# A change to a kernel

A Trainium2 kernel in raw Bass. Each change is traced through the code before it is run; then its result is given, and at the end why.

## The inputs

From the reference program:

~~~python
kernel_name = 'mk_cond_seq_d4_seqx_r4_98c09a'
~~~

The reference program's inputs, by name, type and shape:

~~~text
x: float32 [2, 1024, 256]
cond_1024: float32 [2, 256]
L0_cond_attention_weights: float32 [256, 16]
L0_cond_temperature: float32 [1, 1, 16]
L0_cond_values: float32 [256, 16, 64]
L0_cond_operator: float32 [1024, 256]
L0_cond_ff1: float32 [512, 256]
L0_cond_ff1_bias: float32 [1, 1, 256]
L0_cond_ff2: float32 [256, 256]
L0_cond_ff2_bias: float32 [1, 1, 256]
L0_cond_ln_gamma: float32 [256]
L0_cond_ln_beta: float32 [256]
L1_cond_norm1_w: float32 [256]
L1_cond_film1_w: float32 [256, 512]
L1_cond_film1_b: float32 [512]
L1_cond_q_w: float32 [256, 256]
L1_cond_q_b: float32 [256]
L1_cond_k_w: float32 [256, 256]
L1_cond_k_b: float32 [256]
L1_cond_v_w: float32 [256, 256]
L1_cond_v_b: float32 [256]
L1_cond_proj_w: float32 [256, 256]
L1_cond_proj_b: float32 [256]
L1_cond_norm2_w: float32 [256]
L1_cond_film2_w: float32 [256, 512]
L1_cond_film2_b: float32 [512]
L1_cond_mlp_w1: float32 [256, 1024]
L1_cond_mlp_b1: float32 [1024]
L1_cond_mlp_w2: float32 [1024, 256]
L1_cond_mlp_b2: float32 [256]
L2_cond_ln_g: float32 [256]
L2_cond_ln_b: float32 [256]
L2_cond_Wg: float32 [256, 256]
L2_cond_bg: float32 [256]
L2_cond_Wb: float32 [256, 256]
L2_cond_bb: float32 [256]
L2_cond_Wqkv: float32 [768, 256]
L2_cond_bqkv: float32 [768]
L2_cond_Wp: float32 [256, 256]
L2_cond_bp: float32 [256]
L2_cond_W1: float32 [1024, 256]
L2_cond_b1: float32 [1024]
L2_cond_W2: float32 [256, 1024]
L2_cond_b2: float32 [256]
L3_cond_W_ada: float32 [256, 256]
L3_cond_b_ada: float32 [256]
L3_cond_ln1_g: float32 [256]
L3_cond_ln1_b: float32 [256]
L3_cond_Wqkv: float32 [3072, 256]
L3_cond_qn_g: float32 [64]
L3_cond_qn_b: float32 [64]
L3_cond_kn_g: float32 [64]
L3_cond_kn_b: float32 [64]
L3_cond_Wout: float32 [256, 1024]
L3_cond_mlp_g: float32 [256]
L3_cond_mlp_b: float32 [256]
L3_cond_Wgate: float32 [8, 256]
L3_cond_fc1s: float32 [8, 1024, 256]
L3_cond_b1s: float32 [8, 1024]
L3_cond_fc2s: float32 [8, 256, 1024]
L3_cond_b2s: float32 [8, 256]
~~~

## The kernel

This version passes the check below. Parts that the changes do not touch are left out, as marked.

~~~python
from contextlib import ExitStack
import concourse.bass as bass
from concourse import mybir
F32 = mybir.dt.float32
BF16 = mybir.dt.bfloat16
F32R = mybir.dt.float32r
U32 = mybir.dt.uint32
I32 = mybir.dt.int32
ALU = mybir.AluOpType
ACT = mybir.ActivationFunctionType
AX = mybir.AxisListType
P = 128
B, S, D = 2, 1024, 256
T = B * S // P
TB = S // P
KF = D // P
C = 512
NC = B * S // C
TC = C // P
H = 16
PASSES = ((0, 0), (0, 1), (1, 0))
# ... lines 22 to 27 left out
    def sem(self, name):
        self.held.append(self.nc.alloc_semaphore(name=name))
        return self.held[-1]
# ... lines 31 to 48 left out
    def sem(self, name):
        return self.sems.sem(f"{self.name}_{name}")
# ... lines 51 to 55 left out
        self.g, self.w, self.banks, M = g, w, banks, self.M
# ... lines 57 to 63 left out
        for kf in range(KF):
# ... lines 65 to 88 left out
                dve.tensor_scalar(g["gain"][:, i, k, :], raw[:, i, k, :], 1.0, nw[i][:, k:k + 1],
                                  ALU.add, ALU.mult).then_inc(self.made, 1)
                dve.tensor_copy(g["shift"][:, i, k, :], raw[:, i, KF + k, :]).then_inc(self.made, 1)
# ... lines 92 to 96 left out
        self.g, self.w2, self.w3, self.film, self.banks = g, w2, w3, film, banks
# ... lines 98 to 171 left out
            self.step(dve, dve.tensor_scalar(g["gain2"][:, k, :], gm[:, k, :], self.lg[:, k:k + 1], None, ALU.mult))
            self.step(dve, dve.scalar_tensor_tensor(g["shift2"][:, k, :], gm[:, k, :], self.lb[:, k:k + 1], bt[:, k, :],
                                                    ALU.mult, ALU.add))
# ... lines 175 to 233 left out
def layer0(nc, sems, g, x, w, w1, w2, w3, nt):
    EPS_ATT, EPS_LN = 1e-30, 1e-6
    FT = H * 64 // P
    with Stage(nc, sems, "l0") as s:
# ... lines 238 to 268 left out
        bank = [s.ps(f"bank{i}") for i in range(8)]
# ... lines 270 to 282 left out
        ident = g["ident"]
# ... lines 284 to 309 left out
        NW = 16 * (2 + KF + 1 + 3)
        @block.gpsimd
        def _(pool):
            pool.memset(ident[:, :], 0.0).then_inc(madei, 1)
# ... lines 314 to 335 left out
            def lo_rows(c):
                cc = slice(c * C, (c + 1) * C)
                pool.wait_ge(attr, c + 1)
                pool.tensor_tensor(rhl[32:32 + H, c % 2, :], att[:, cc], rhl[0:H, c % 2, :].bitcast(F32), ALU.subtract).then_inc(los, 1)
# ... lines 340 to 347 left out
            for k in range(KF):
                pool.wait_ge(whi, k + 1)
                pool.tensor_tensor(val[1][:, k, :], val32[:, k, :], val[0][:, k, :].bitcast(F32), ALU.subtract).then_inc(vlo, 1)
            for c in range(NC):
# ... lines 352 to 362 left out
                for j in range(FT):
# ... lines 364 to 366 left out
                    pool.tensor_tensor(ap[1][:, n % 3, :], aT[:, n % 2, :], ap[0][:, n % 3, :].bitcast(F32),
                                       ALU.subtract).then_inc(alo, 1)
                pool.wait_ge(wload, NW)
# ... lines 370 to 376 left out
        def _(act):
            for c in range(NC):
                act.wait_ge(xturned, (c + 1) * KF)
                act.activation(xT[:, 1, c * C:(c + 1) * C], bank[3 + c % 2 * 2][:, :], ACT.Copy).then_inc(xcopied_a, 1)
            act.wait_ge(vload, 16)
            for k in range(KF):
                act.activation(val[0][:, k, :], val32[:, k, :], ACT.Copy).then_inc(whi, 1)
            def csum_hi(c):
# ... lines 385 to 387 left out
                for k in range(KF):
                    act.activation(cp[0][:, k, :], csum[:, k, c * C:(c + 1) * C], ACT.Copy).then_inc(chi, 1)
            act.wait_ge(awl, 32)
            csum_hi(0)
            for b in range(B):
                act.wait_ge(attmax, b + 1)
                for c in range(S // C):
                    act.activation(att[:, b * S + c * C:b * S + (c + 1) * C], scores[b * 2 + c][0:H, :], ACT.Exp,
                                   bias=nbias[:, b:b + 1], scale=temp[:, 0:1]).then_inc(attexp, 1)
                if b == 0:
                    act.wait_ge(sel_m, 2)
                    act.activation(sel[:, :, :], self32, ACT.Copy).then_inc(selr, 1)
            def at_hi(n):
# ... lines 401 to 403 left out
                act.activation(ap[0][:, n % 3, :], aT[:, n % 2, :], ACT.Copy).then_inc(ahi, 1)
            act.wait_ge(rload, 16)
            for h in range(2):
                act.activation(op[0][:, h * FT // 2:(h + 1) * FT // 2, :], op32[:, h * FT // 2:(h + 1) * FT // 2, :],
                               ACT.Copy).then_inc(whi, 1)
            act.wait_ge(wload, NW)
            act.activation(ff1o[0][:, :, :], ff1[:, KF:2 * KF, :], ACT.Copy).then_inc(whi, 1)
            for c in range(NC):
                for j in range(FT):
# ... lines 413 to 416 left out
                    act.activation(rb[:, n % 2, :], bank[n % 2][:, :], ACT.Copy).then_inc(rbc, 1)
# ... lines 418 to 431 left out
                for m in range(KF):
                    act.activation(oT[:, m, :], bank[4 + m][:, :], ACT.Identity, bias=vec[:, m, b:b + 1]).then_inc(opc, 1)
                    act.activation(oTp[0][:, m, :], bank[4 + m][:, :], ACT.Identity, bias=vec[:, m, b:b + 1]).then_inc(opc, 1)
                for m in range(KF):
                    act.wait_ge(f1s, c * KF + m + 1)
                    act.activation(r1[:, m, :], bank[6 + m][:, :], ACT.Relu, bias=b1[:, m:m + 1]).then_inc(f1c, 1)
# ... lines 438 to 440 left out
        def _(pe):
# ... lines 442 to 500 left out
            for c in range(NC):
# ... lines 502 to 521 left out
                if c == 0:
                    pe.wait_ge(wload, NW)
# ... lines 524 to 534 left out
                for m in range(KF):
                    for k in range(KF):
                        for p_, (x, y) in enumerate(PASSES):
                            mm = pe.matmul(bank[6 + m][:, :], ff1o[x][:, k, m * P:(m + 1) * P], oTp[y][:, k, :],
                                           start=False, stop=k == KF - 1 and p_ == 2)
# ... lines 540 to 547 left out
        def _(dve):
# ... lines 549 to 554 left out
            def cumulate(kf, b):
                cc = slice(b * S, (b + 1) * S)
                dve.tensor_tensor_scan(csum[:, kf, cc], xT[:, kf, cc], zero, 0.0, ALU.add, ALU.add).then_inc(cum, 1)
            def csum_lo(c):
                dve.wait_ge(chi, (c + 1) * KF)
                for k in range(KF):
                    dve.tensor_tensor(cp[1][:, k, :], csum[:, k, c * C:(c + 1) * C], cp[0][:, k, :].bitcast(F32),
                                      ALU.subtract).then_inc(clo, 1)
# ... lines 563 to 582 left out
            def rows(c, i):
                w_ = C // PIECES
                cc = slice(c * C + i * w_, c * C + (i + 1) * w_)
                dve.wait_ge(dens, 2 * (c + 1))
                dc = slice(i * w_, (i + 1) * w_)
# ... lines 588 to 603 left out
            dve.tensor_tensor(rhl[32:32 + H, 0, :], att[:, 0:C], rhl[0:H, 0, :].bitcast(F32), ALU.subtract).then_inc(los, 1)
            maxima(1)
            for h in range(2):
                dve.wait_ge(whi, KF + h + 1)
                at = slice(h * FT // 2, (h + 1) * FT // 2)
                dve.tensor_tensor(op[1][:, at, :], op32[:, at, :], op[0][:, at, :].bitcast(F32), ALU.subtract).then_inc(olo, 1)
            dve.wait_ge(whi, KF + 3)
            dve.tensor_tensor(ff1o[1][:, :, :], ff1[:, KF:2 * KF, :], ff1o[0][:, :, :].bitcast(F32), ALU.subtract).then_inc(olo, 1)
            def layernorm_stats(c):
# ... lines 613 to 617 left out
                ts = slice(c * TC, (c + 1) * TC)
                step(dve.tensor_scalar(rstd[:, ts], mv[:, ts, 1], EPS_LN, None, ALU.add))
                dve.reciprocal(rstd[:, ts], rstd[:, ts]).then_inc(stats, 1)
            def layernorm(c):
                dve.wait_ge(rstds, c + 1)
                for tt in range(c * TC, (c + 1) * TC):
                    dve.tensor_scalar(X[:, tt, :], res[:, tt, :], mv[:, tt, 0:1], rstd[:, tt:tt + 1],
                                      ALU.subtract, ALU.mult).then_inc(lnd, 1)
            for c in range(NC):
# ... lines 627 to 656 left out
                for m in range(KF):
                    dve.tensor_tensor(oTp[1][:, m, :], oT[:, m, :], oTp[0][:, m, :].bitcast(F32), ALU.subtract).then_inc(ohi, 1)
# ... lines 659 to 661 left out
                for t in range(TC):
# ... lines 663 to 665 left out
                    to = X if c == NC - 1 else res
                    dve.tensor_tensor(to[:, tt, :], bank[4 + t // 2][:, (t % 2) * D:(t % 2 + 1) * D], res[:, tt, :],
# ... lines 668 to 677 left out
class NormTurn:
    OWN = 0
    def __init__(self, s, X, gain, shift, ident, banks, eps, mean=True, bufs=2, name="norm"):
        self.X, self.gain, self.shift, self.ident, self.banks = X, gain, shift, ident, banks
        self.eps, self.mean, self.bufs = eps, mean, bufs
# ... lines 683 to 685 left out
        self.out = s.sb(f"{name}_out", [P, bufs, KF, C])
        self.chain, self.inverse, self.root = s.sem(f"{name}_chain"), s.sem(f"{name}_inverse"), s.sem(f"{name}_root")
        self.normed, self.turned, self.ready = s.sem(f"{name}_normed"), s.sem(f"{name}_turned"), s.sem(f"{name}_ready")
# ... lines 689 to 695 left out
    def dve_stats(self, dve, c):
        ts = slice(c * TC, (c + 1) * TC)
        for t in range(c * TC, (c + 1) * TC):
            dve.bn_stats(self.st[:, t, :], self.X[:, t, :]).then_inc(self.chain, 1)
        for i, t in enumerate(range(c * TC, (c + 1) * TC)):
# ... lines 701 to 715 left out
    def act_root(self, act, c):
        act.wait_ge(self.inverse, c + 1 - self.OWN)
        ts = slice(c * TC, (c + 1) * TC)
        act.activation(self.rstd[:, ts], self.rstd[:, ts], ACT.Sqrt).then_inc(self.root, 1)
    def dve_norm(self, dve, c):
        dve.wait_ge(self.root, c + 1)
        if c >= 2:
            dve.wait_ge(self.turned, (c - 1) * KF)
        for t in range(TC):
            tt = c * TC + t
            slot = self.slot(c, t)
            if self.mean:
                ins = dve.tensor_scalar(slot, self.X[:, tt, :], self.mv[:, tt, 0:1], self.rstd[:, tt:tt + 1],
                                        ALU.subtract, ALU.mult)
# ... lines 730 to 732 left out
    def pe_turn(self, pe, c):
        pe.wait_ge(self.normed, c + 1)
        if c >= 1:
            pe.wait_ge(self.ready, c * KF)
        for kf in range(KF):
            for t in range(TC):
                mm = pe.transpose(self.banks[kf][:, t * P:(t + 1) * P],
                                  self.slot(c, t)[:, kf * P:(kf + 1) * P], self.ident[:, :])
            mm.then_inc(self.turned, 1)
    def act_scale(self, act, c):
        b = c * C // S
        for kf in range(KF):
            act.wait_ge(self.turned, c * KF + kf + 1)
            act.activation(self.out[:, c % self.bufs, kf, :], self.banks[kf][:, :], ACT.Identity,
                           bias=self.shift[:, kf, b:b + 1], scale=self.gain[:, kf, b:b + 1]).then_inc(self.ready, 1)
    def wait_ready(self, eng, c):
        eng.wait_ge(self.ready, (c + 1) * KF)
class CarriedNorm(NormTurn):
    FIRST, SMALL = slice(0, TC * D), 3840
    def __init__(self, sems, carry, X, eps, mean, name):
        self.X, self.eps, self.mean, self.bufs, self.steps = X, eps, mean, 2, 0
        at = self.SMALL
        self.xnA = carry[:, self.FIRST].rearrange("p (t d) -> p t d", d=D)
        self.st = carry[:, at:at + 6 * T].rearrange("p (t n) -> p t n", n=6)
        self.mv = carry[:, at + 6 * T:at + 8 * T].rearrange("p (t n) -> p t n", n=2)
# ... lines 758 to 768 stand in the diff
    n = ap.shape[-1]
    return ap.rearrange("(a n) -> a n", a=1).broadcast_to([P, n])
def columns(ap):
    return ap.rearrange("(k p) -> p k", p=P)
def layer1_qkv(nc, sems, g, w, norm):
    with Stage(nc, sems, "l1qkv") as s:
        full, vf = s.sb("qk", [P, 2 * KF, C]), s.sb("v", [P, TC, D])
        X = g["X"]
        wq, wk, wv = (g[f"l1_{n}"] for n in ("qw", "kw", "vw"))
        st, mv, rstd = s.sb("l0_st", [P, TC, 6]), s.sb("l0_mv", [P, TC, 2]), s.sb("l0_rstd", [P, TC])
        bq, bk = s.sb("bq", [P, KF]), s.sb("bk", [P, KF])
        bqs = s.sb("bqs", [P, KF])
        bv = s.sb("bv", [P, D])
        bank = [s.ps(f"bank{i}") for i in range(8)]
        nt = norm.attach(s, g["gain"][:, 0], g["shift"][:, 0], g["ident"], bank[0:2])
# ... lines 784 to 796 left out
        def _(act):
            nt.act_scale(act, 0)
# ... lines 799 to 802 left out
            act.activation(bqs[:, :], bq[:, :], ACT.Copy, scale=SC).then_inc(scaled, 1)
            act.wait_ge(scaled, 1)
            def qk(c):
                for n, (bias, sc) in enumerate(((bqs, SC), (bk, 1.0))):
                    for m in range(KF):
# ... lines 808 to 810 left out
                        act.activation(full[:, n * KF + m, :], bank[2 + n * KF + m][:, :], ACT.Identity,
                                       bias=bias[:, m:m + 1], scale=sc).then_inc(qkc, 1)
            for c in range(NC):
                if c >= 1:
                    act.wait_ge(vs, c * 2)
                if c + 1 < NC:
                    nt.act_scale(act, c + 1)
# ... lines 818 to 821 left out
        def _(pe):
            nt.pe_turn(pe, 0)
            for c in range(NC):
# ... lines 825 to 827 left out
                for n, wt in enumerate((wq, wk)):
# ... lines 829 to 845 left out
        def _(dve):
# ... lines 847 to 858 left out
            for i in range(TC):
                dve.scalar_tensor_tensor(X[:, last + i, :], X[:, last + i, :], mv[:, i, 0:1], g["l0_gam"],
                                         ALU.subtract, ALU.mult).then_inc(gained0, 1)
# ... lines 862 to 888 left out
        def _(pool):
            for c in range(NC):
                for i in range(2 * KF):
                    pool.wait_ge(qkh, c * 4 + i + 1)
                    pool.tensor_tensor(qk_part(1, c, i), full[:, i, :], qk_part(0, c, i).bitcast(F32),
                                       ALU.subtract).then_inc(qkl, 1)
                for t in range(TC):
                    tt = c * TC + t
                    pool.wait_ge(vh, tt + 1)
                    pool.tensor_tensor(g["vp"][1][:, tt, :], vf[:, t, :], g["vp"][0][:, tt, :].bitcast(F32),
                                       ALU.subtract).then_inc(vl, 1)
def layer1_attention(nc, sems, g, w, nt):
    with Stage(nc, sems, "l1att") as s:
        X, qp, kp, vp, ident = g["X"], g["qp"], g["kp"], g["vp"], g["ident"]
        wp, bp = s.sb("wp", [P, KF, D]), g["l1_bp"]
# ... lines 904 to 918 left out
        def _(sp):
            sp.dma_start(wp[:, :, :], w["pw"].rearrange("(k p) n -> p k n", p=P)).then_inc(loaded, 16)
# ... lines 921 to 929 left out
        def _(pe):
            use = [0]
            def turn(t):
                pe.wait_ge(exps, t + 1)
                for half in range(2):
                    if use[0] >= 2:
                        pe.wait_ge(emptied, use[0] - 1)
                    for i in range(TC):
                        mm = pe.transpose(ring[use[0] % 2][:, i * P:(i + 1) * P],
                                          prob[:, t % 2, (half * TC + i) * P:(half * TC + i + 1) * P], ident[:, :])
                    mm.then_inc(filled, 1)
                    use[0] += 1
            def mix(gr):
# ... lines 943 to 946 left out
                for m in range(KF):
                    for k in range(TB):
                        for i, (x, y) in enumerate(PASSES):
# ... lines 950 to 952 left out
            def project(gr):
# ... lines 954 to 956 left out
                for half in range(2):
                    pe.wait_ge(emptied, use[0] - 1)
                    for i in range(2):
                        for m in range(KF):
                            tk = half * 2 + i
                            mm = pe.matmul(ring[use[0] % 2][:, i * D:(i + 1) * D], oT[:, m, tk * P:(tk + 1) * P],
                                           wp[:, m, :], start=m == 0, stop=m == KF - 1)
                    mm.then_inc(filled, 1)
                    use[0] += 1
            for t in range(T + 1):
                if t < T:
# ... lines 968 to 970 left out
                    for c in range(S // C):
                        for kf in range(KF):
                            for i, (x, y) in enumerate(PASSES):
# ... lines 974 to 983 left out
        def _(dve):
            use, added = [0], {}
            def empty(t):
                for half in range(2):
                    dve.wait_ge(his, 2 * t + half + 1)
                    dve.tensor_tensor(place(1, t, half), ring[use[0] % 2][:, :].rearrange("p (k q) -> p k q", k=TC),
                                      place(0, t, half).bitcast(F32), ALU.subtract).then_inc(emptied, 1)
# ... lines 991 to 1021 left out
        def _(act):
            def high(t):
                for half in range(2):
# ... lines 1025 to 1028 left out
                    act.activation(place(0, t, half), ring[use % 2][:, :].rearrange("p (k q) -> p k q", k=TC),
                                   ACT.Copy).then_inc(his, 1)
            for t in range(T + 1):
# ... lines 1032 to 1042 left out
                if t >= 1 and t % TC == 0:
# ... lines 1044 to 1046 left out
                    for m in range(KF):
                        act.wait_ge(outs, gr * KF + m + 1)
                        act.activation(oT[:, m, :], ob[m][:, :], ACT.Copy).then_inc(outc, 1)
def layer1_mlp(nc, sems, g, w, w2nd, norm, nxt):
    F = 4 * D // P
    with Stage(nc, sems, "l1mlp") as s:
# ... lines 1053 to 1061 left out
        bank = [s.ps(f"bank{i}") for i in range(8)]
        nt = norm.attach(s, g["gain"][:, 1], g["shift"][:, 1], g["ident"], bank[0:2])
        xbs, ups, upc, yhs, yls, downs, downc, whs, wls, xhs, xls = (s.sem(n) for n in (
# ... lines 1065 to 1074 left out
        def _(sp):
# ... lines 1076 to 1080 left out
            for to, src in ((g["w2qkvT"], w2nd["WqkvT"]), (g["w2pT"], w2nd["WpT"])):
                sp.dma_start(to.rearrange("p (k n) -> p k n", k=KF), src.rearrange("(k p) n -> p k n", p=P)).then_inc(kept, 16)
# ... lines 1083 to 1086 left out
        def _(pool):
            pool.wait_ge(loaded, 32)
            for c in range(NC):
                if c >= 2:
                    pool.wait_ge(downs, (c - 1) * 2)
                for j in range(F):
                    n = c * F + j
                    pool.wait_ge(yhs, n + 1)
                    pool.tensor_tensor(yp[1][:, c % 2, j, :], y[:, n % 4, :], yp[0][:, c % 2, j, :].bitcast(F32),
                                       ALU.subtract).then_inc(yls, 1)
# ... lines 1097 to 1099 left out
        def _(act):
            def high(quads):
                for q in quads:
# ... lines 1103 to 1105 left out
                    act.activation(hi, src, ACT.Copy).then_inc(whs, 1)
# ... lines 1107 to 1111 left out
            for c in range(NC):
# ... lines 1113 to 1115 left out
                for j in range(F):
# ... lines 1117 to 1122 left out
                    act.activation(y[:, n % 4, :], bank[2 + n % 4][:, :], ACT.Gelu, bias=b1[:, j:j + 1]).then_inc(upc, 1)
# ... lines 1124 to 1126 left out
        def _(pe):
            nt.pe_turn(pe, 0)
            def down(c):
                pe.wait_ge(yls, (c + 1) * F)
                pe.wait_ge(wls, 6)
# ... lines 1132 to 1141 left out
            for c in range(NC):
# ... lines 1143 to 1145 left out
                for j in range(F):
                    n = c * F + j
                    if n == 0 or n == F // 2:
                        pe.wait_ge(first_lo if n == 0 else wls, 2)
# ... lines 1150 to 1161 left out
        def _(dve):
            def split(c):
# ... lines 1164 to 1168 left out
                for kf in range(KF):
                    dve.wait_ge(xhs, c * KF + kf + 1)
                    dve.tensor_tensor(xp[1][:, c % 2, kf, :], nt.out[:, c % 2, kf, :], xp[0][:, c % 2, kf, :].bitcast(F32),
                                      ALU.subtract).then_inc(xls, 1)
# ... lines 1173 to 1178 left out
            def low(quads, made):
                for q in quads:
                    src, hi, lo = quarters[q]
                    dve.wait_ge(whs, q + 1)
                    dve.tensor_tensor(lo, src, hi.bitcast(F32), ALU.subtract).then_inc(made, 1)
# ... lines 1184 to 1206 left out
            dve.wait_ge(nt.turned, 3 * KF)
            nxt.dve_norm(dve, 0)
            residual(NC - 1)
def load_head_part(sp, tiles, parts, n, part, hd, loaded):
    (K, Q), (q, k) = tiles, parts
    p_, c = divmod(part, 2)
    r = slice(c * hd, (c + 1) * hd)
    sp.dma_start(Q[r, p_, :].bitcast(F32), q[p_, n, :, :]).then_inc(loaded, 16)
    sp.dma_start(K[r, p_, :].bitcast(F32), k[p_, n, :, c * C:(c + 1) * C]).then_inc(loaded, 16)
class Heads:
# ... lines 1217 to 1220 left out
        self.V, self.out, self.ident, self.hd, self.vscale = V, out, ident, hd, vscale
# ... lines 1222 to 1260 left out
        for sem, value in self.pending:
# ... lines 1262 to 1276 left out
    def pe_program(self, pe):
# ... lines 1278 to 1289 left out
        def turn(g):
# ... lines 1291 to 1293 left out
            for kk in range(TB):
                for half in range(2):
# ... lines 1296 to 1298 left out
                    if kk == TB - 1:
                        mm.then_inc(self.turned, 1)
# ... lines 1301 to 1320 left out
    def empty(self, eng, g, half):
        n, t = divmod(g, TB)
        eng.wait_ge(self.turned, 2 * g + half + 1)
        if t == 0:
            self.need(eng, self.outs, n - 1)
        at = t * P + half * P // 2
# ... lines 1327 to 1330 left out
        else:
            eng.activation(dst, src, ACT.Copy).then_inc(self.emptied_a, 1)
# ... lines 1333 to 1347 left out
    def act_program(self, act):
        def ocopy(n):
            act.wait_ge(self.outs, n + 1)
            self.need(act, self.stored[n % 2], 32 * (n // 2))
            act.activation(self.osb[:, n % 2, :], self.ob[n % 2][:, :], ACT.Copy).then_inc(self.ocopied, 1)
# ... lines 1353 to 1381 left out
class NarrowPairs:
# ... lines 1383 to 1390 left out
    def __init__(self, s, parts, V, out, ident, hd, vscale, tiles, pending, later):
# ... lines 1392 to 1400 left out
        self.shift = s.sb("shift", [P, 4 * TB])
# ... lines 1402 to 1406 left out
        (self.constants, self.staged, self.rowsums, self.maxes, self.high, self.split, self.turned, self.shifted,
# ... lines 1408 to 1410 left out
        self.q, self.k = parts
# ... lines 1412 to 1422 left out
    def sp_program(self, sp):
# ... lines 1424 to 1437 left out
        def place_shift(m):
            u = m % self.SLOTS
            sp.wait_ge(self.turned, m + 1)
            for h in range(2):
                for q in range(4):
                    r, row = 32 * q + h * 2 * TB, 64 * h + self.SPLIT
                    sp.dma_start(self.Q[u][row:row + 2, :].bitcast(F32).rearrange("a (t q w) -> a t q w", t=TB, q=4)[:, :, q, :],
                                 self.shift[r:r + 2 * TB, :]).then_inc(self.shifted, 16)
        self.last_store(sp)
        for sem, value in self.pending:
# ... lines 1448 to 1534 left out
    def dve_program(self, dve):
        for m in self.TURNS:
            for k in range(TB):
# ... lines 1538 to 1540 left out
                if not self.there(mr):
                    continue
# ... lines 1543 to 1547 left out
                if tr == TB - 1:
                    dve.wait_ge(self.maxes, 2 * TB * (mr + 1))
                    self.need(dve, self.turned, mr)
                    nm = self.nm[:, mr % 2, :].rearrange("p (h t) -> p h t", h=2)
                    parts = self.parts_nm[:, :].rearrange("p (h a t) -> p h a t", h=2, a=2)
                    dve.tensor_copy(parts[:, :, 0, :], nm).then_inc(self.high, 1)
                    dve.wait_ge(self.high, mr + 1)
                    dve.tensor_tensor(parts[:, :, 1, :], nm, parts[:, :, 0, :].bitcast(F32), ALU.subtract).then_inc(self.split, 1)
                    dve.wait_ge(self.split, mr + 1)
                    self.need(dve, self.shifted, 8 * 16 * mr)
                    dve.transpose(self.shift[:, :], self.parts_nm[:, :].bitcast(F32)).then_inc(self.turned, 1)
# ... lines 1559 to 1571 left out
    def act_program(self, act):
        def ocopy(m):
            act.wait_ge(self.mixed, TB * (m + 1))
            self.need(act, self.stored[m % 2], 16 * self.STORES * (m // 2))
            act.activation(self.osb[:, m % 2, :], self.ob[:, :], ACT.Copy).then_inc(self.ocopied, 1)
        for sem, value in self.pending:
            act.wait_ge(sem, value)
        for m in self.TURNS:
            for k in range(TB):
                g = TB * m + k
                mr, tr = self.ahead(m, k)
                for phase in range(2):
                    if phase == 1 and k == self.LAG - 1 and self.there(m - 1):
                        ocopy(m - 1)
                    if not self.there(m):
                        continue
# ... lines 1588 to 1604 left out
            self.need(pool, self.mixed, TB * (m - self.SLOTS + 1))
            for h in range(2):
                ins = pool.tensor_copy(self.vs[:, m % self.SLOTS, h, :, 0:self.hd], self.V[:, 2 * m + h, :, :])
            ins.then_inc(self.staged, 1)
        for c in range(NC // B):
            self.tokens.pool_shift(pool, c)
def layer2_qkv(nc, sems, g, w, norm):
    HD = D // H
    with Stage(nc, sems, "l2qkv") as s:
        X, V, wT = g["X"], g["V2"], g["w2qkvT"]
        wv_ = wT[:, :].rearrange("p (k m c) -> p k c m", k=KF, c=3)
        bc, br = g["bc2"], g["br2"]
        full = s.sb("full", [P, 2, 4, C])
# ... lines 1618 to 1624 stand in the diff
            b, at = c * C // S, c * C % S
            for n in range(4):
                qk, m = divmod(n, KF)
                for part, (src, made) in enumerate(((hi, his), (lo, los))):
                    sp.wait_ge(made, c * 4 + n + 1)
                    h0 = b * H + m * (P // HD)
                    sp.dma_start(g["q2k2"][qk][h0:h0 + P // HD, part, :, at:at + C],
                                 src[:, c % 2, n, :].bitcast(F32)).then_inc(stored, 16)
        g["l2_last_store"] = lambda sp: store(sp, NC - 1)
        g["l2_second_pair"] = second
        block = s.block()
        @block.sync
        def _(sp):
            for c in range(NC):
                if c >= 2:
                    m = c - 2
                    sp.wait_ge(ones, 2 * (m + 1))
                    load_pair(sp, (g["l2K"][m], g["l2Q"][m]), g["q2k2"], m, HD, (early, second)[m])
                if c < NC - 1:
                    store(sp, c)
                if c < NC // B:
                    sp.wait_ge(stored, (c + 1) * 8 * 16)
            sp.wait_ge(early, 8 * 16)
# ... lines 1648 to 1660 stand in the diff
                    act.wait_ge(sums, c * 4 + n + 1)
                    if n == 0 and c >= 2:
                        act.wait_ge(los, (c - 1) * 4)
                    act.activation(full[:, c % 2, n, :], bank[2 + n][:, :], ACT.Identity,
                                   bias=bc[:, m, i:i + 1]).then_inc(fulls, 1)
            for c in range(NC):
# ... lines 1667 to 1673 stand in the diff
        @block.tensor
# ... lines 1675 to 1698 stand in the diff
        def _(dve):
            nt.dve_norm(dve, 1)
            nt.dve_stats(dve, 3)
            bv = br[:, 2:3 * D:3].rearrange("p (h d) -> p h d", h=H)
            def split(c):
                b = c * C // S
                if c >= 2:
                    dve.wait_ge(stored, (c - 1) * 8 * 16)
                for n in range(4):
                    dve.wait_ge(fulls, c * 4 + n + 1)
                    dve.tensor_copy(hi[:, c % 2, n, :], full[:, c % 2, n, :]).then_inc(his, 1)
                    dve.wait_ge(his, c * 4 + n + 1)
                    dve.tensor_tensor(lo[:, c % 2, n, :], full[:, c % 2, n, :], hi[:, c % 2, n, :].bitcast(F32),
                                      ALU.subtract).then_inc(los, 1)
# ... lines 1713 to 1717 left out
            for c in range(NC):
                if c + 2 < NC:
                    nt.dve_norm(dve, c + 2)
                split(c)
def heads_stage(nc, sems, g, name, form, parts, V, out, hd, vscale, side, tiles, pending, first=None, tokens=None, later=()):
    with Stage(nc, sems, name) as s:
        heads = form(s, parts, V, out, g["ident"], hd, vscale, tiles, pending, *later)
# ... lines 1725 to 1741 left out
class HeadsToTokens:
    J = H * 64 // P
    PIECES, LOADS = J * D // C, 4
    def __init__(self, sems, g, out):
        self.out, self.raw, self.wT = out, g["o3T"], g["w3oT"]
        self.parts = [g["w3o_hi"], g["w3o_lo"]]
        self.loaded = [sems.sem(f"l3o_loaded{c}") for c in range(NC)]
        self.high, self.split = sems.sem("l3o_weights_hi"), sems.sem("l3o_weights_lo")
    def sp_load(self, sp, c, i):
        n = self.J // self.LOADS
        h0, at = c * C // S * H + 2 * n * i, c * C % S
        sp.dma_start(self.raw[:, c % 2, n * i:n * (i + 1), :],
                     self.out[h0:h0 + 2 * n, :, at:at + C].rearrange("(j h) d s -> (h d) j s", h=2)).then_inc(self.loaded[c], 16)
    def pool_split(self, pool, i):
        at = slice(i * C, (i + 1) * C)
        pool.tensor_copy(self.parts[0][:, at], self.wT[:, at]).then_inc(self.high, 1)
        pool.wait_ge(self.high, i + 1)
        pool.tensor_tensor(self.parts[1][:, at], self.wT[:, at], self.parts[0][:, at].bitcast(F32), ALU.subtract).then_inc(self.split, 1)
def project_out(nc, sems, g, name, o):
    J, W = o.J, 32
    with Stage(nc, sems, name) as s:
        X, ident = g["X"], g["ident"]
        parts = [s.sb(f"oT_{n}", [P, 2, J, C], F32R) for n in ("hi", "lo")]
        xT = s.sb("xT", [P, 2, KF, C])
        wg, byexpert = s.sb("wgate", [P, KF, W]), s.sb("by_expert", [P, C])
        bank = [s.ps(f"bank{i}") for i in range(4)]
        tb = [s.ps(f"turned{kf}") for kf in range(KF)]
        lgb = s.ps("logits")
        zeroed, padded, his, los, sums, added, turned, xcopied, lgs, kept, back = (s.sem(n) for n in (
# ... lines 1771 to 1785 left out
        def _(act):
            def copy(c):
                for kf in range(KF):
                    act.wait_ge(turned, c * KF + kf + 1)
                    if c >= 2:
                        act.wait_ge(lgs, c - 1)
                    act.activation(xT[:, c % 2, kf, :], tb[kf][:, :], ACT.Copy).then_inc(xcopied, 1)
            for c in range(NC):
# ... lines 1794 to 1796 left out
                for j in range(J):
                    act.activation(parts[0][:, c % 2, j, :], o.raw[:, c % 2, j, :], ACT.Copy).then_inc(his, 1)
# ... lines 1799 to 1802 left out
        def _(pe):
            def turn(c):
# ... lines 1805 to 1807 left out
                for kf in range(KF):
                    for t in range(TC):
                        mm = pe.transpose(tb[kf][:, t * P:(t + 1) * P], X[:, c * TC + t, kf * P:(kf + 1) * P], ident[:, :])
                    mm.then_inc(turned, 1)
# ... lines 1812 to 1816 left out
            pe.wait_ge(o.split, o.PIECES)
            for c in range(NC):
                for t in range(TC):
# ... lines 1820 to 1822 left out
                    for j in range(J):
                        if t == 0:
                            pe.wait_ge(los, c * J + j + 1)
                        for p_, (x, y) in enumerate(PASSES):
                            mm = pe.matmul(bank[n % 4][:, (t % 2) * D:(t % 2 + 1) * D], parts[x][:, c % 2, j, t * P:(t + 1) * P],
                                           o.parts[y][:, j * D:(j + 1) * D], start=j == 0 and p_ == 0, stop=j == J - 1 and p_ == 2)
# ... lines 1829 to 1839 left out
            for t in range(TC):
                mm = pe.transpose(tb[0][:, t * P:(t + 1) * P], byexpert[:, t * P:(t + 1) * P], ident[:, :])
            mm.then_inc(back, 1)
        @block.vector
        def _(dve):
            def low(c):
                for j in range(J):
# ... lines 1847 to 1849 left out
                    dve.tensor_tensor(parts[1][:, c % 2, j, :], o.raw[:, c % 2, j, :], parts[0][:, c % 2, j, :].bitcast(F32),
                                      ALU.subtract).then_inc(los, 1)
# ... lines 1852 to 1865 left out
class ResultsL2:
    HD, J = D // H, KF
    SB = H * S // P
    def __init__(self, sems, g, out, w):
        (self.out, self.total), self.g, self.w = out, g, w
        V = g["V2"]
# ... lines 1872 to 1921 left out
class TokensL2:
    EPS, AT = 1e-5, TC * D + 11 * T
    def __init__(self, sems, g, o, nt):
        self.g, self.o, self.nt, self.X, self.steps, self.product_count, self.done_count = g, o, nt, g["X"], 0, 0, 0
        self.products, self.done_pool = sems.sem("l2_products"), sems.sem("l2_done_by_pool")
        small, at = g["n4"], self.AT
# ... lines 1928 to 1965 left out
    def act_root(self, act, c):
        cs = slice(c * TC, (c + 1) * TC)
        act.wait_ge(self.inverse, c + 1 - self.nt.OWN)
        act.activation(self.rstd[:, cs], self.mv[:, cs, 1], ACT.Sqrt, bias=self.nt.eps_tile[:, 0:1]).then_inc(self.root, 1)
# ... lines 1970 to 1973 left out
    def dve_centre(self, dve, c, temp):
        for t in range(TC):
            tt = c * TC + t
            dve.scalar_tensor_tensor(temp(t), self.X[:, tt, :], self.mv[:, tt, 0:1],
                                     self.g["rgain2"][:, tt // TB, :], ALU.subtract, ALU.mult).then_inc(self.scaled, 1)
# ... lines 1979 to 2019 left out
class NormTurnParts(CarriedNorm):
    SMALL, OWN = TC * D, 2
    def __init__(self, sems, carry, X, eps, mean, name):
        super().__init__(sems, carry, X, eps, mean, name)
        self.tmp = carry[:, self.SMALL + 10 * T:self.SMALL + 11 * T]
        self.written, self.split = sems.sem(f"{name}_written"), sems.sem(f"{name}_split")
# ... lines 2026 to 2030 left out
    def act_root(self, act, c):
        act.wait_ge(self.inverse, c + 1 - self.OWN)
        ts = slice(c * TC, (c + 1) * TC)
        act.activation(self.rstd[:, ts], self.mv[:, ts, 1], ACT.Sqrt, bias=self.eps_tile[:, 0:1]).then_inc(self.root, 1)
# ... lines 2035 to 2040 left out
    def attach(self, s, gain, shift, ident, banks, eps_tile):
        super().attach(s, gain, shift, ident, banks)
        self.eps_tile = eps_tile
        self.parts = [s.sb(f"norm_{n}", [P, self.bufs, KF, C], F32R) for n in ("hi", "lo")]
        return self
    def act_scale(self, act, c):
        b = c * C // S
        if c >= self.bufs:
            act.wait_ge(self.split, (c - self.bufs + 1) * KF)
        for kf in range(KF):
            act.wait_ge(self.turned, c * KF + kf + 1)
            for to, sem in ((self.out[:, c % self.bufs, kf, :], self.written), (self.parts[0][:, c % self.bufs, kf, :], self.ready)):
                act.activation(to, self.banks[kf][:, :], ACT.Identity, bias=self.shift[:, kf, b:b + 1],
                               scale=self.gain[:, kf, b:b + 1]).then_inc(sem, 1)
    def dve_split(self, dve, c):
        for kf in range(KF):
            dve.wait_ge(self.written, c * KF + kf + 1)
            dve.wait_ge(self.ready, c * KF + kf + 1)
            dve.tensor_tensor(self.parts[1][:, c % self.bufs, kf, :], self.out[:, c % self.bufs, kf, :],
                              self.parts[0][:, c % self.bufs, kf, :].bitcast(F32), ALU.subtract).then_inc(self.split, 1)
    def wait_split(self, eng, c):
        eng.wait_ge(self.split, (c + 1) * KF)
def layer3_qkv(nc, sems, g, w, o, l2, norm):
    HD, W = 64, H * 64
    OUT, LATER = {1: 2, 5: 3}, {2: 1, 7: 2, 11: 3}
    with Stage(nc, sems, "l3qkv") as s:
        X, wp, ident = g["X"], (g["w3hi"], g["w3lo"]), g["ident"]
# ... lines 2068 to 2070 left out
        nt = norm.attach(s, g["gain3"], g["shift3"], ident, [tb[:, kf * C:(kf + 1) * C] for kf in range(KF)], heps)
# ... lines 2072 to 2079 left out
        (sums, copied, squared, vs, vc, ch, inverse, root, normed, turned, fulls, his, los) = (s.sem(n) for n in (
# ... lines 2081 to 2108 left out
        def _(pe):
            def turn(tt, i):
# ... lines 2111 to 2114 left out
                for j in range(8):
                    for h in range(2):
# ... lines 2117 to 2119 left out
                        if j == 7:
                            mm.then_inc(turned, 1)
            nt.pe_turn(pe, 0)
            for tt in range(T):
# ... lines 2124 to 2126 left out
                for j in range(6):
# ... lines 2128 to 2133 left out
                    for kf in range(KF):
                        if tt == 0 and j == 0:
                            pe.wait_ge(nt.split, kf + 1)
# ... lines 2137 to 2159 left out
        def _(act):
            nt.act_scale(act, 0)
            def round_hi(tt, i):
# ... lines 2163 to 2165 left out
                act.activation(hi[:, i, :], full[:, i, :], ACT.Copy).then_inc(his, 1)
            for tt in range(T):
# ... lines 2168 to 2173 left out
                for i in range(2):
                    act.wait_ge(sums, tt * 2 + i + 1)
                    act.activation(qk[:, tt % 2, i * W:(i + 1) * W], sumb[i][:, :], ACT.Copy).then_inc(copied, 1)
# ... lines 2177 to 2261 left out
class ExpertWeights:
# ... lines 2263 to 2272 left out
        self.split = [sems.sem(f"moe_w{m + 1}_lo") for m in range(2)]
    def load(self, sp, e, m):
# ... lines 2275 to 2277 left out
        to = dst[:, e % 2, :].rearrange("p (k n) -> p k n", n=self.w[src].shape[2])
# ... lines 2279 to 2293 left out
def layer3_experts(nc, sems, g, w, out, ew):
# ... lines 2295 to 2300 left out
    with Stage(nc, sems, "choose") as s:
        X, ident = g["X"], g["ident"]
        bank = [s.ps(f"bank{i}") for i in range(6)]
# ... lines 2304 to 2310 left out
        same, below, tmp = s.sb("same", [P, P]), s.sb("below", [P, P]), s.sb("tmp", [P, P])
# ... lines 2312 to 2510 left out
        def _(act):
# ... lines 2512 to 2520 left out
            for t in range(T):
                act.activation(xn[:, t, :], X[:, t, :], ACT.Identity, bias=nmean[:, t:t + 1],
                               scale=rstd[:, t:t + 1]).then_inc(normed, 1)
            def tokens(e):
# ... lines 2525 to 2528 left out
                for kf in range(KF):
                    for to, sem in ((gT[:, e % 2, kf, :], gts), (gp[0][:, e % 2, kf, :], ghs)):
                        act.activation(to, tb[:, kf * CAP:(kf + 1) * CAP], ACT.Identity,
                                       bias=g["mlpb"][:, kf:kf + 1], scale=g["mlpg"][:, kf:kf + 1]).then_inc(sem, 1)
            tokens(0)
            act.wait_ge(bl, 16 * 2 * E)
            for e in range(E):
                for q in range(PAIRS):
                    act.wait_ge(ups, e * PAIRS + q + 1)
                    for j in (2 * q, 2 * q + 1):
# ... lines 2539 to 2542 left out
                        if j % 2:
                            if e >= 2 and q == 0:
                                act.wait_ge(downs, e - 1)
                            act.activation(yp[0][:, e % 2, j, :], up_sum, ACT.Gelu_apprx_tanh,
                                           bias=b1[:, e, j:j + 1]).then_inc(yodd, 1)
# ... lines 2548 to 2555 left out
        def _(dve):
# ... lines 2557 to 2577 left out
            def norm(k):
# ... lines 2579 to 2634 left out
            def indices(e):
                p_ = part[:, e % 2, :, :]
# ... lines 2637 to 2686 left out
SHORT = {
# ... lines 2688 to 2709 left out
        sb(always, "ident", [P, P])
        sb(always, "condT", [P, KF, B])
        sb(always, "gain", [P, 2, KF, B])
        sb(always, "shift", [P, 2, KF, B])
# ... lines 2714 to 2758 left out
                        sb(qkv3, "w3hi", [P, KF * 3 * H * 64], F32R)
                        sb(qkv3, "w3lo", [P, KF * 3 * H * 64], F32R)
# ... lines 2761 to 2787 left out
def kernel(**inputs):
# ... lines 2789 to 2793 left out
    turned = {f"L{i}_cond_{name}" for i in range(4) for short, name in SHORT[i].items() if short.endswith("T")}
# ... lines 2795 to 2803 left out
~~~

## The check

Each version is built for the chip and then run in the instruction-level simulator with its race detector on. The run must end, and the outputs must be finite and agree with the reference within bounds. A version can fail by a data race, a semaphore race, a deadlock, NaN or inf, wrong values, a read of memory that it has not written, or a refusal by the build. The simulator fills memory that was never written with NaN and refuses most reads of bytes that still belong to an earlier tile. The race detector takes semaphore waits and drains, with what follows from them, as order. Queue order serves between TensorE's matmuls and transposes, except in the row-tile case below; on another engine it does not order a compute instruction's write after an earlier compute instruction's read, whatever the distance. It also counts as data races, when nothing orders them, two engines on one PSUM bank and 32-partition quadrant, reads included; two matmuls from different row tiles of one tiling mode into one bank and quadrant; and two Pool instructions in which different Q7 cores both read or both write the same 16 partitions, the cores being counted from each operand's start partition. A wait on an engine's compute instruction covers its earlier compute instructions. Most reads of SBUF or PSUM bytes last written under another tensor's name are refused, padding included.

## Change 1, to the kernel above

~~~diff
--- before.py
+++ after.py
@@ -758,11 +758,28 @@
         self.rstd, self.sq = carry[:, at + 8 * T:at + 9 * T], carry[:, at + 9 * T:at + 10 * T]
         self.chain, self.inverse, self.root, self.normed, self.turned, self.ready = (sems.sem(f"{name}_{n}") for n in (
             "chain", "inverse", "root", "normed", "turned", "ready"))
-    def attach(self, s, gain, shift, ident, banks):
+    def attach(self, s, gain, shift, ident, banks, parts=None):
         self.gain, self.shift, self.ident, self.banks = gain, shift, ident, banks
         self.xnB = s.sb("norm_xn", [P, TC, D])
         self.out = s.sb("norm_out", [P, self.bufs, KF, C])
+        self.parts = parts
+        if parts:
+            self.written, self.split = s.sem("norm_written"), s.sem("norm_split")
         return self
+    def act_scale_parts(self, act, c):
+        b = c * C // S
+        if c >= self.bufs:
+            act.wait_ge(self.split, (c - self.bufs + 1) * KF)
+        for kf in range(KF):
+            act.wait_ge(self.turned, c * KF + kf + 1)
+            for to, sem in ((self.out[:, c % self.bufs, kf, :], self.written), (self.parts[0][:, c % self.bufs, kf, :], self.ready)):
+                act.activation(to, self.banks[kf][:, :], ACT.Identity, bias=self.shift[:, kf, b:b + 1],
+                               scale=self.gain[:, kf, b:b + 1]).then_inc(sem, 1)
+    def pool_split(self, pool, c):
+        for kf in range(KF):
+            pool.wait_ge(self.ready, c * KF + kf + 1)
+            pool.tensor_tensor(self.parts[1][:, c % self.bufs, kf, :], self.out[:, c % self.bufs, kf, :],
+                               self.parts[0][:, c % self.bufs, kf, :].bitcast(F32), ALU.subtract).then_inc(self.split, 1)
     def slot(self, c, t):
         return (self.xnB if c % 2 else self.xnA)[:, t, :]
 def rows(ap):
@@ -1618,7 +1635,13 @@
         hi, lo = s.sb("hi", [P, 2, 4, C], F32R), s.sb("lo", [P, 2, 4, C], F32R)
         ones, early, second = s.sem("k_ones"), s.sem("first_pair"), s.sem("second_pair")
         bank = [s.ps(f"bank{i}") for i in range(8)]
-        nt = norm.attach(s, g["gain2"], g["shift2"], g["ident"], bank[0:2])
+        NW, NX = KF * 3 * D, 2 * KF * C
+        free = g["w3hi"][:, :], g["w3lo"][:, :]
+        wparts = [f[:, 0:NW] for f in free]
+        wp = [x.rearrange("p (k m c) -> p k c m", k=KF, c=3) for x in wparts]
+        xparts = [f[:, NW:NW + NX].rearrange("p (u k c) -> p u k c", u=2, k=KF) for f in free]
+        whs, wls = s.sem("weights_hi"), s.sem("weights_lo")
+        nt = norm.attach(s, g["gain2"], g["shift2"], g["ident"], bank[0:2], xparts)
         sums, fulls, his, los, stored, vs, vc = (s.sem(n) for n in (
             "qk_sum", "qk_full", "qk_hi", "qk_lo", "stored", "v_sum", "v_copied"))
         def store(sp, c):
@@ -1648,13 +1671,24 @@
         g["l2_pending"] = [(stored, NC * 8 * 16)]
         @block.gpsimd
         def _(pool):
+            for k in range(KF):
+                at = slice(k * 3 * D, (k + 1) * 3 * D)
+                pool.wait_ge(whs, k + 1)
+                pool.tensor_tensor(wparts[1][:, at], wT[:, at], wparts[0][:, at].bitcast(F32), ALU.subtract).then_inc(wls, 1)
+            nt.pool_split(pool, 0)
+            pool.wait_ge(nt.split, KF)
             for u in range(NarrowPairs.SLOTS):
                 for h in range(2):
                     pool.memset(g["l2K"][u][64 * h + 32:64 * h + 64, :].bitcast(F32), 1.0).then_inc(ones, 1)
                     pool.wait_ge(ones, 2 * u + h + 1)
+            for c in range(1, NC):
+                nt.pool_split(pool, c)
         @block.scalar
         def _(act):
-            nt.act_scale(act, 0)
+            nt.act_scale_parts(act, 0)
+            for k in range(KF):
+                at = slice(k * 3 * D, (k + 1) * 3 * D)
+                act.activation(wparts[0][:, at], wT[:, at], ACT.Copy).then_inc(whs, 1)
             def qk(c):
                 for n in range(4):
                     i, m = divmod(n, KF)
@@ -1667,7 +1701,7 @@
                 if c >= 1:
                     act.wait_ge(vs, c * 2)
                 if c + 1 < NC:
-                    nt.act_scale(act, c + 1)
+                    nt.act_scale_parts(act, c + 1)
                 if c == 0:
                     nt.act_root(act, 3)
                 qk(c)
@@ -1675,24 +1709,37 @@
         def _(pe):
             nt.pe_turn(pe, 0)
             for c in range(NC):
-                nt.wait_ready(pe, c)
+                if c == 0:
+                    pe.wait_ge(nt.written, KF)
                 if c + 1 < NC:
                     nt.pe_turn(pe, c + 1)
+                if c >= 1:
+                    pe.wait_ge(nt.split, (c + 1) * KF)
                 for n in range(4):
                     i, m = divmod(n, KF)
                     if c >= 1:
                         pe.wait_ge(fulls, (c - 1) * 4 + n + 1)
                     for kf in range(KF):
-                        mm = pe.matmul(bank[2 + n][:, :], wv_[:, kf, i, m * P:(m + 1) * P],
-                                       nt.out[:, c % 2, kf, :], start=kf == 0, stop=kf == KF - 1)
+                        if c == 0:
+                            mm = pe.matmul(bank[2 + n][:, :], wv_[:, kf, i, m * P:(m + 1) * P],
+                                           nt.out[:, c % 2, kf, :], start=kf == 0, stop=kf == KF - 1)
+                            continue
+                        for p_, (x, y) in enumerate(PASSES):
+                            mm = pe.matmul(bank[2 + n][:, :], wp[x][:, kf, i, m * P:(m + 1) * P],
+                                           nt.parts[y][:, c % 2, kf, :], start=kf == 0 and p_ == 0,
+                                           stop=kf == KF - 1 and p_ == 2)
                     mm.then_inc(sums, 1)
+                if c == 0:
+                    pe.wait_ge(wls, KF)
+                    pe.wait_ge(nt.split, KF)
                 for t in range(TC):
                     if c >= 1 and t % 2 == 0:
                         pe.wait_ge(vc, (c - 1) * TC + t + 2)
                     for kf in range(KF):
-                        mm = pe.matmul(bank[6 + t // 2][:, (t % 2) * D:(t % 2 + 1) * D],
-                                       nt.out[:, c % 2, kf, t * P:(t + 1) * P], wv_[:, kf, 2, :],
-                                       start=kf == 0, stop=kf == KF - 1)
+                        for p_, (x, y) in enumerate(PASSES):
+                            mm = pe.matmul(bank[6 + t // 2][:, (t % 2) * D:(t % 2 + 1) * D],
+                                           nt.parts[x][:, c % 2, kf, t * P:(t + 1) * P], wp[y][:, kf, 2, :],
+                                           start=kf == 0 and p_ == 0, stop=kf == KF - 1 and p_ == 2)
                     if t % 2:
                         mm.then_inc(vs, 1)
         @block.vector
~~~

### Trace

1. The diff, in order.
   - `CarriedNorm.attach` gains `parts=None` and, when given, two semaphores, `written` and `split`.
   - New `act_scale_parts` writes `out` and `parts[0]` from banks 0 and 1. New `pool_split` writes `parts[1]`.
   - `layer2_qkv` carves weight parts and activation parts out of `g["w3hi"]` and `g["w3lo"]`, and adds `whs` and `wls`.
   - Pool gets the weight lows and four activation splits around the `l2K` memsets.
   - ACT uses `act_scale_parts` and rounds the weights.
   - PE keeps fp32 Q/K for c=0, uses three passes for Q/K at c>=1, and three passes for V at every c.

2. `attach` and its subclass. `NormTurnParts.attach` calls `super().attach(s, gain, shift, ident, banks)`, so `parts` is None there. Its `written` and `split` from `__init__` stay, and it then sets its own `parts`. Other callers pass five arguments. No caller breaks.

3. Shapes. NW = 2·3·256 = 1536 and NX = 2·2·512 = 2048, which end at element 3584. `w3hi` and `w3lo` have KF·3·H·64 = 6144 elements. Weights occupy 0..1535 and activations 1536..3583, so they are disjoint. `(u k c)` with u=2 and k=2 gives c=512, which matches `banks[kf]`. The byte offset 6144 is a multiple of 4. The tensors are F32R, so ACT and Pool write that dtype and matmul operands pair F32R with F32R. Pool operands are all SBUF, which the Trainium skill requires because GpSimd has no PSUM port.

4. Are `w3hi` and `w3lo` allocated and otherwise unused at this time? The `sb(qkv3, ...)` calls are printed. The place where `layer2_qkv` is called and where the level-3 weights are filled are left out. No printed line writes these tensors during this stage, and the verdict cannot rest on a guess.

5. Who orders `wT` for its new readers, ACT and Pool? It is loaded in `layer1_mlp` with `.then_inc(kept, 16)`. The previous PE code in this stage read `wv_`, a view of the same tensor, and its full body in the diff has no wait on `kept`. The load was therefore settled for PE before this stage, by a wait on `kept` ahead of the stage boundary. Is the boundary enough for ACT and Pool too? The lines of `Stage` are left out. Other stages, such as `layer1_qkv`, have Pool end on an unwaited `tensor_tensor` whose output `vp` PE reads in the following stage, so the boundary orders across engines.

6. Weight parts. ACT does k=0 on 0..767 (`whs`=1) and k=1 on 768..1535 (`whs`=2). Pool waits `whs` k+1, writes the low half and brings `wls` to 2. PE waits `pe.wait_ge(wls, KF)` at c=0, before the first use of `wp` in V. Each read column, up to i=2 and m·P+127, is inside a written block. `wls` >= 2 implies `whs` >= 2. Later trips follow on the PE queue.

7. First activation trip. ACT waits `turned` 1, writes out[0,kf=0] (`written`=1) and parts[0] (`ready`=1), then the same for kf=1. Pool waits `ready` kf+1 but not `written`. Could it read `out` too early? The `out` write precedes the `ready` instruction on ACT, and a wait on a compute instruction covers the engine's earlier compute instructions. PE's c=0 Q/K reads only `out` after `pe.wait_ge(nt.written, KF)`, and that is exactly its data. V reads parts after `split` >= 2, which carries `ready` with it.

8. Banks 0 and 1. Now two ACT reads follow each turn, the second raising `ready`. `pe_turn(c+1)` waits `ready` (c+1)·KF: 2 before turn 1, 4 before turn 2, 6 before turn 3. The removed `wait_ready` at c=0 is replaced within `pe_turn(1)` for the banks. Both reads are finished each time, so no bank conflict arises.

9. Slot reuse. At ACT trip c=1, `act.wait_ge(vs, 2)` comes first. V of c=0 gives two increments (t=1, 3), so 2 covers PE's fp32 reads of out[0] and its reads of parts slot 0. `act_scale_parts(2)` then waits `split` >= 2, covering Pool's reads of out[0]. At trip c=2, `vs` >= 4 and `split` >= 4 cover slot 1 before c=3. Pool overwrites parts[1] slot 0 only after `ready` 5, which ACT issued after `vs` 2, so PE's reads of it are ordered as well.

10. Pool neighbours. The `tensor_tensor`s start at partition 0 on all operands, so cores own their own partitions. The memsets start at partition 32 or 96 for 32 partitions, so cores 0 and 1 write partitions of other cores. The Trainium skill's GPSIMD page warns that successive Pool instructions do not order the cores. `pool.wait_ge(nt.split, KF)` stands before the first memset and covers the weight splits too. After each memset `pool.wait_ge(ones, 2 * u + h + 1)` stands, so the splits for c=1..3 start after the last memset.

11. Is there a cycle? Pool's start needs ACT's scale(0) and weights, which need turn 0 only. PE at c=0 needs turn 1 (`normed` 2 from DVE, `ready` 2), then `wls` and `split` 2, none of which needs V. ACT scale(1) needs turn 1, issued before PE waits on Pool. PE at c=1 issues turn 2 (`normed` 3, `ready` 4) and then waits `split` 4, which needs scale(1) and Pool. ACT at c=1 needs `vs` 2, already produced, then turn 2. PE's last trip waits `split` 8 from scale(3), issued by ACT at c=2 after `vs` 4 and turn 3. SP's wait on `ones` is only delayed. No ring closes.

12. Accumulation. Q/K starts at kf=0, p_=0 and stops at kf=1, p_=2, six matmuls per bank. V has two halves per bank, and the second `start` clears only bits after the first half is complete, since t ends before t+1. The PASSES products hi·hi, hi·lo and lo·hi are paired consistently, x on the stationary parts and y on the moving parts. Only the lo·lo term is dropped. Fp32 Q/K at c=0 mixes harmlessly.

13. Semaphores. Each of the four new ones has a single incrementing engine and rising thresholds, so no wait is met by different producers.

14. Weighing. The riskiest new access is ACT rewriting slot 0 at c=2 while PE and Pool may still read it. It is closed by `act.wait_ge(vs, c * 2)` together with `act.wait_ge(self.split, (c - self.bufs + 1) * KF)`. What remains is the unprinted lifetime of `w3hi` and `w3lo`. The forecast is a pass.

Verdict before the run: it passes the check (chance of passing: 84 in 100).

### Result

The version passed the check.

## Why change 1 passed

A near version failed with a data race:

~~~text
RaceCondition: Serialization hazard (Pool instruction with Q7 core 2 writing SBUF partitions 32-47 then Pool instruction with Q7 core 0 writing SBUF partitions 32-47): the earlier instruction is Pool instruction #195 and engine Pool is only synchronized with Pool instructions through #191 when the current instruction issues; two Q7 cores both reading, or both writing, the same 16 SBUF partitions at the same time can corrupt data and hang the Pool engine (seen on trn2 hardware). Make the Pool engine wait for the earlier instruction's completion before it issues the current one.
Earlier instruction:
[cut]
~~~

From that version to this one:

~~~diff
--- before.py
+++ after.py
@@ -1677,4 +1677,5 @@
                 pool.tensor_tensor(wparts[1][:, at], wT[:, at], wparts[0][:, at].bitcast(F32), ALU.subtract).then_inc(wls, 1)
             nt.pool_split(pool, 0)
+            pool.wait_ge(nt.split, KF)
             for u in range(NarrowPairs.SLOTS):
                 for h in range(2):
~~~

The riskiest place is on Pool, where `nt.pool_split(pool, 0)` is followed by the `l2K` memsets. The split's `tensor_tensor` starts at partition 0, so core 2 writes partitions 32-47. The first memset covers `64 * h + 32:64 * h + 64`, which is 32-63 for h=0, so its core 0 writes 32-47. The tensors differ, but the partitions are shared.

`pool.wait_ge(nt.split, KF)` keeps this right. Both splits of c=0 must complete before the first memset, and a wait on an engine's compute instruction also covers the weight splits before it.

The near version lacks only this line. Its message names this shape: core 2, then core 0, both writing partitions 32-47, with Pool synchronized through #191 and the earlier instruction #195. The pair is likely a c=0 split and the h=0 memset of u=0. The waits on `nt.ready` before the memsets concern ACT and do not order Pool behind its own split.

The rule comes from the message and the check's text. The Trainium skill's GPSIMD page says likewise that successive Pool instructions are no barrier between cores. On the far side, `pool.wait_ge(ones, 2 * u + h + 1)` after every memset protects the splits of c=1..3.

On a chip. No chip run of this version is shown, and a pass in the simulator leaves that open.

The trace in hindsight. The forecast was right. Step 10 decided it, with the start partitions, the wait on `nt.split` and the waits on `ones`. Step 4 left the lifetime of `w3hi` and `w3lo` to left-out lines. Step 5 rested on the unprinted body of `Stage` and on an "unwaited" Pool output, although later waits on `vl` could stand in left-out lines. The pass settles both doubts for the simulator: no race, no read of another tensor's bytes and no wrong values were reported. The recounted slot and wait values in steps 8 and 9 (`ready` 2, 4, 6; `vs` 2, 4; `split` 2, 4) agree with the code.

To carry over. When Pool work starting at partition 0 is added next to Pool memsets starting at another partition, check that Pool waits for its own earlier instruction on both sides, even where the tensors differ.
